# A change to a kernel

A Trainium2 kernel in raw Bass. Each change is traced through the code before it is run; then its result is given, and at the end why.

## The inputs

From the reference program:

~~~python
kernel_name = 'mk_adj_ffn_d1_adj_r2_e0c368'
~~~

The reference program's inputs, by name, type and shape:

~~~text
x: float32 [128, 64, 128]
adj: float32 [64, 64]
L0_gnn_W1: float32 [256, 128]
L0_gnn_b1: float32 [256]
L0_gnn_g1: float32 [256]
L0_gnn_be1: float32 [256]
L0_gnn_W2: float32 [128, 256]
L0_gnn_b2: float32 [128]
L0_gnn_g2: float32 [128]
L0_gnn_be2: float32 [128]
L0_ffn_router_w: float32 [8, 128]
L0_ffn_w1: float32 [8, 341, 128]
L0_ffn_w2: float32 [8, 128, 341]
L0_ffn_w3: float32 [8, 341, 128]
~~~

## The kernel

This version passes the check below. Parts that the changes do not touch are left out, as marked.

~~~python
import concourse.bass as bass
from concourse import mybir
from contextlib import ExitStack
P = 128
B, N, C = 128, 64, 128
TOK = B * N
T = TOK // P
GT = 4
GR = T // GT
GC = GT * P
QT = T // 4
HID = 256
HALVES = HID // P
E, TOPK, HF = 8, 2, 341
EPS = 1e-5
CHUNKS = (20, 32, 12)
RING = 8
UNIT = 2
UNITS = RING // UNIT
SLOTS = tuple(-(-(TOPK * nt + E - 1) // RING) * RING for nt in CHUNKS)
NS = sum(SLOTS)
ROW = C + 1
HA = 342
HB = 2 * HF - HA
PAD = 512 - HA
KC = 114
KJ = (KC, KC, HF - 2 * KC)
def build(nc, x, adj, gw1, gw2, gvec, rw, w13, w2, out):
    f32, f32r, i32 = mybir.dt.float32, mybir.dt.float32r, mybir.dt.int32
    ACT, ALU, AX = mybir.ActivationFunctionType, mybir.AluOpType, mybir.AxisListType.X
    ds = bass.ds
    V, S = nc.vector, nc.scalar
    chunk0 = [sum(CHUNKS[:c]) for c in range(len(CHUNKS))]
    slot0 = [sum(SLOTS[:c]) for c in range(len(CHUNKS))]
    NTX, NSX = max(CHUNKS), max(SLOTS)
    sent = [nc.dram_tensor(f"sent{c}", [s * P, ROW], f32, kind="Internal").ap() for c, s in enumerate(SLOTS)]
    back = [nc.dram_tensor(f"back{c}", [s * P, C], f32, kind="Internal").ap() for c, s in enumerate(SLOTS)]
    with ExitStack() as ctx:
        def sb(name, shape, dt=f32):
            return ctx.enter_context(nc.sbuf_tensor(name, shape, dt))
        def sem(name):
            return ctx.enter_context(nc.semaphore(name))
        xs = sb("xs", [P, T, C])
        big = sb("big", [P, 2 * TOK + T])
        hid = [big[:, h * TOK:(h + 1) * TOK] for h in range(HALVES)]
        gout = hid[0]
        zrow = big[:, TOK:TOK + T * ROW].rearrange("p (t r) -> p t r", r=ROW)
# ... lines 48 to 51 left out
        arena = sb("arena", [P, 2 * QT * C + 2 * GC + 2 * HF + 3 * C])
        at = [0]
        def part(n):
            at[0] += n
            return arena[:, at[0] - n:at[0]]
        fring = part(2 * QT * C).rearrange("p (t c) -> p t c", c=C)
        aggT = part(2 * GC).rearrange("p (b n) -> p b n", b=2)
        st13 = part(2 * HF)
        st2 = part(3 * C)
        at[0] = 0
        zslot = part(RING * ROW).rearrange("p (s r) -> p s r", r=ROW)
        lists_at = at[0]
        sil = part(2 * HF).rearrange("p (b n) -> p b n", b=2)
        hsl = part(2 * 3 * KC).rearrange("p (b n) -> p b n", b=2)
        ysl = part(RING * C).rearrange("p (s c) -> p s c", c=C)
        zTr = part(2 * GC).rearrange("p (b n) -> p b n", b=2)
        at[0] = lists_at
        first = part(E * NTX)
        ran = part(E * NTX + 1)
        tmp = [first, ran[:, 1:]] + [part(E * NTX) for _ in range(5)]
        so_e, slot_cmp = first[0:1, 0:NSX], arena[0:1, at[0] - 5 * E * NTX:at[0]]
        ident, ones = sb("ident", [P, P]), sb("ones", [P, P])
        blk, ahat = sb("blk", [P, P]), sb("ahat", [P, P])
        gw1s, gw2s = sb("gw1s", [P, HID]), sb("gw2s", [P, HALVES, C])
        vec, rws = sb("vec", [P, 9]), sb("rws", [P, E])
        b1, g1, be1 = vec[:, 0:2], vec[:, 2:4], vec[:, 4:6]
        b2, g2, be2 = vec[:, 6:7], vec[:, 7:8], vec[:, 8:9]
        zero = sb("zero", [P, ROW])
        st6 = sb("st6", [P, T, 6])
        hst = sb("hst", [P, HALVES, GR * 6])
        ost = sb("ost", [P, GR * 6])
        mean, rstd, nmr = sb("mean", [P, T]), sb("rstd", [P, T]), sb("nmr", [P, T])
        rv, rs, rt = sb("rv", [P, T]), sb("rs", [P, T]), sb("rt", [P, T])
        mv = sb("mv", [P, HALVES, 2])
# ... lines 86 to 89 left out
        gate2 = sb("gate2", [P, T])
# ... lines 91 to 93 left out
        sm = sb("sm", [P, 6, NTX])
        cnt = sb("cnt", [P, 4, E])
        cnti = sb("cnti", [P, 2, E], i32)
        before = sb("before", [P, P])
        ps = ctx.enter_context(nc.psum_tensor("ps", [P, 8, 512], f32))
# ... lines 99 to 116 left out
        dseq = sem("dseq")
        root_in, root_out = sem("root_in"), sem("root_out")
        adj_col, adj_sc, adj_T, adj_ok = sem("adj_col"), sem("adj_sc"), sem("adj_T"), sem("adj_ok")
        nmr_ok, f_act = sem("nmr_ok"), sem("f_act")
        f_ready, agg_mm, agg_ev = sem("f_ready"), sem("agg_mm"), sem("agg_ev")
        hid_mm, hid_ev = sem("hid_mm"), sem("hid_ev")
        bn1_ok, bn2_ok, relu_ok = sem("bn1_ok"), sem("bn2_ok"), sem("relu_ok")
        out_mm, out_ev, ostat = sem("out_mm"), sem("out_ev"), sem("ostat")
        bnout, outT_mm, x2_ok = sem("bnout"), sem("outT_mm"), sem("x2_ok")
        z_ok, zr_mm, zr_ev, logit_mm = sem("z_ok"), sem("zr_mm"), sem("zr_ev"), sem("logit_mm")
        ex_in, ex_out = sem("ex_in"), sem("ex_out")
        v2_ok, sel_ok, rank_mm = sem("v2_ok"), sem("sel_ok"), sem("rank_mm")
        routed, etab_ok = sem("routed"), sem("etab_ok")
        sent_k0, sent_k1 = [sem(f"sent_k0_{h}") for h in range(2)], sem("sent_k1")
        regate = sem("regate")
        slot_in = [sem(f"slot_in{u}") for u in range(UNITS)]
        slot_out = [sem(f"slot_out{u}") for u in range(UNITS)]
        zT_mm, zh_ok, zl_ok = sem("zT_mm"), sem("zh_ok"), sem("zl_ok")
        h13_mm, silu_ok, h_ok = sem("h13_mm"), sem("silu_ok"), sem("h_ok")
        hT_mm, hTh_ok, hTl_ok = sem("hT_mm"), sem("hTh_ok"), sem("hTl_ok")
        y_mm, y_lo, y_ev = sem("y_mm"), sem("y_lo"), sem("y_ev")
        got_k0, got_k1 = [sem(f"got_k0_{h}") for h in range(2)], sem("got_k1")
        stored = sem("stored")
        block = ctx.enter_context(nc.Block())
        @block.sync
        def _(sp):
            xv = x.rearrange("(t p) c -> p t c", p=P)
            def load_x(q):
                sp.dma_start(xs[:, q * QT:(q + 1) * QT, :], xv[:, q * QT:(q + 1) * QT, :]).then_inc(x_in[q], 16)
            sp.dma_start(blk[0:N, 0:N], adj).then_inc(adj_in, 16)
            sp.dma_start(blk[N:P, N:P], adj).then_inc(adj_in, 16)
            load_x(0)
            sp.dma_start(gw1s[:, :], gw1).then_inc(par_in, 16)
            sp.dma_start(vec[:, :], gvec).then_inc(par_in, 16)
            for q in range(1, 4):
                load_x(q)
            sp.dma_start(gw2s[:, :, :], gw2.rearrange("(h p) o -> p h o", p=P)).then_inc(par_in, 16)
            sp.dma_start(rws[:, :], rw).then_inc(par_in, 16)
            with sp.Fori(0, E) as e:
                sp.wait_ge(split, e * 4 + 1)
                sp.dma_start(st13, w13[:, ds(e * (2 * HF), 2 * HF)]).then_inc(stage13_in, 16)
                sp.dma_start(st2[0:KC, :].rearrange("p (j c) -> p j c", j=3)[:, 0:2, :],
                             w2[ds(e * HF, 2 * KC), :].rearrange("(j p) c -> p j c", p=KC)).then_inc(stage2_in, 16)
                sp.dma_start(st2[0:KJ[2], 2 * C:3 * C], w2[ds(e * HF + 2 * KC, KJ[2]), :]).then_inc(stage2_in, 16)
            def step(src, u, src_row, dst, dst_row, done):
                if done is not None:
                    sp.wait_ge(y_ev, done)
                if dst is not None:
                    sp.dma_start(dst[ds(dst_row, UNIT * P), :].rearrange("(s p) c -> p s c", p=P),
                                 ysl[:, UNIT * u:UNIT * u + UNIT, :]).then_inc(slot_out[u], 16)
                if src is not None:
                    sp.dma_start(zslot[:, UNIT * u:UNIT * u + UNIT, :],
                                 src[ds(src_row, UNIT * P), :].rearrange("(s p) c -> p s c", p=P)).then_inc(slot_in[u], 16)
            for c in range(len(CHUNKS)):
                sp.wait_ge(sent_k1, 16 * (chunk0[c] + CHUNKS[c]))
                for u in range(UNITS):
                    n = slot0[c] // UNIT + u
                    step(sent[c], u, u * UNIT * P,
                         back[c - 1] if c else None, (SLOTS[c - 1] - RING + u * UNIT) * P if c else None,
                         UNIT * (n - UNITS + 1) if c else None)
                with sp.Fori(1, SLOTS[c] // RING) as r:
                    for u in range(UNITS):
                        step(sent[c], u, r * (RING * P) + u * UNIT * P,
                             back[c], r * (RING * P) + (u * UNIT - RING) * P,
                             r * RING + (slot0[c] + u * UNIT - RING + UNIT))
            for u in range(UNITS):
                step(None, u, None, back[-1], (SLOTS[-1] - RING + u * UNIT) * P, NS - RING + (u + 1) * UNIT)
        @block.gpsimd
        def _(gp):
            gp.memset(blk[0:N, N:P], 0.0).then_inc(cleared, 1)
            gp.memset(blk[N:P, 0:N], 0.0).then_inc(cleared, 1)
            gp.wait_ge(cleared, 2)
            gp.memset(st2, 0.0).then_inc(split, 1)
            gp.memset(zero[:, :], 0.0).then_inc(consts, 1)
            gp.memset(ident[:, :], 0.0).then_inc(consts, 1)
            gp.memset(ones[:, :], 1.0).then_inc(consts, 1)
            gp.iota(revi[:, :], [[-1, E]], base=E, channel_multiplier=0).then_inc(consts, 1)
            gp.iota(soi, [[1, NSX]], base=0, channel_multiplier=0).then_inc(consts, 1)
            gp.wait_ge(consts, 5)
            gp.affine_select(out=ident[:, :], in_=ident[:, :], compare_op=ALU.not_equal, fill=1.0,
# ... lines 197 to 201 left out
            with gp.Fori(0, E) as e:
# ... lines 203 to 205 left out
                gp.wait_ge(split, e * 4 + 2)
                gp.tensor_tensor(w13s[:, lo], st13, w13s[:, hi].bitcast(f32), ALU.subtract).then_inc(split, 1)
                gp.wait_ge(stage2_in, e * 32 + 32)
                parts = w2s[:, ds(e * (6 * C), 6 * C)].rearrange("p (j b c) -> p j b c", j=3, b=2)
                raw = st2[0:KC, :].rearrange("p (j c) -> p j c", j=3)
                gp.tensor_copy(parts[:, :, 0, :], raw).then_inc(split, 1)
                gp.wait_ge(split, e * 4 + 4)
                gp.tensor_tensor(parts[:, :, 1, :], raw, parts[:, :, 0, :].bitcast(f32), ALU.subtract).then_inc(split, 1)
            for c, s in enumerate(SLOTS):
                gp.dma_start(sent[c].rearrange("(p s) r -> p s r", p=P),
                             zero[:, :].unsqueeze(1).broadcast_to([P, s, ROW])).then_inc(zeroed, 16)
            gp.wait_ge(zeroed, 16 * len(CHUNKS))
            halves = [((t0, t0 + nt // 2), (t0 + nt // 2, t0 + nt)) for t0, nt in zip(chunk0, CHUNKS)]
            done0, got0 = [0, 0], [0, 0]
            for c, nt in enumerate(CHUNKS):
                gp.wait_ge(routed, c + 1)
                for k in range(TOPK):
                    for h, (a, b) in enumerate(halves[c]):
                        if k:
                            gp.wait_ge(sent_k0[h], 16 * done0[h])
                            gp.tensor_copy(zrow[:, a:b, C], gate2[:, a:b]).then_inc(regate, 1)
                            gp.wait_ge(regate, 2 * c + h + 1)
                        else:
                            done0[h] += b - a
                        for t in range(a, b):
                            gp.indirect_dma_start(sent[c], bass.IndirectOffsetOnAxis(idx[k][:, t:t + 1], 0),
                                                  zrow[:, t, :], None).then_inc(sent_k1 if k else sent_k0[h], 16)
            ov = out.rearrange("(t p) c -> p t c", p=P)
            for c, nt in enumerate(CHUNKS):
                tiles = slice(chunk0[c], chunk0[c] + nt)
                for u in range(UNITS):
                    gp.wait_ge(slot_out[u], 16 * ((slot0[c] + SLOTS[c]) // RING))
                for k in range(TOPK):
                    for h, (a, b) in enumerate(halves[c]):
                        if k:
                            gp.wait_ge(got_k0[h], 16 * got0[h])
                        else:
                            got0[h] += b - a
                        for t in range(a, b):
                            gp.indirect_dma_start(xs[:, t, :], None, back[c],
                                                  bass.IndirectOffsetOnAxis(idx[k][:, t:t + 1], 0),
                                                  compute_op=ALU.add).then_inc(got_k1 if k else got_k0[h], 16)
                gp.wait_ge(got_k1, 16 * (chunk0[c] + nt))
                gp.dma_start(ov[:, tiles, :], xs[:, tiles, :]).then_inc(stored, 16)
            gp.wait_ge(stored, 16 * len(CHUNKS))
        @block.scalar
        def _(act):
            roots = [0]
            def root(cols):
                roots[0] += 1
                act.wait_ge(root_in, roots[0])
                S.activation(rs[:, cols], rv[:, cols], ACT.Sqrt).then_inc(root_out, 1)
            root(slice(0, 1))
            def ln_tile(g):
                if g >= 2 * QT // GT:
                    act.wait_ge(agg_mm, g - 2 * QT // GT + 1)
                t = g * GT + GT - 1
                S.activation(fring[:, t % (2 * QT), :], xs[:, t, :], ACT.Identity,
                             bias=nmr[:, t:t + 1], scale=rstd[:, t:t + 1]).then_inc(f_act, 1)
            def agg_out(g, b, first=False):
                act.wait_ge(agg_mm, g + 1)
                if not first:
                    act.wait_ge(hid_mm, g * 2 - 2)
                S.activation(aggT[:, b, :], psA[b], ACT.Copy).then_inc(agg_ev, 1)
            def hid_out(g, b):
                for h in range(HALVES):
                    act.wait_ge(hid_mm, g * 2 + (h + 1))
                    S.activation(hid[h][:, ds(g * GC, GC)], psH[b][:, h, :], ACT.Identity,
                                 bias=b1[:, h:h + 1]).then_inc(hid_ev, 1)
            G1 = QT // GT
            root(slice(0, QT))
            act.wait_ge(nmr_ok, 1)
            for g in range(G1):
                ln_tile(g)
            act.wait_ge(par_in, 64)
            for g in range(GR):
                if g == G1 - 1:
                    root(slice(QT, T))
                    act.wait_ge(nmr_ok, 2)
                    ln_tile(g + 1)
                    ln_tile(g + 2)
# ... lines 287 to 291 left out
                if G1 - 1 <= g < GR - 3:
                    ln_tile(g + 3)
            root(slice(0, 2))
            act.wait_ge(bn1_ok, 1)
            with act.Fori(0, GR) as g:
                for h in range(HALVES):
                    S.activation(hid[h][:, ds(g * GC, GC)], hid[h][:, ds(g * GC, GC)], ACT.Relu,
                                 bias=bnsh[:, h:h + 1], scale=bnsc[:, h:h + 1]).then_inc(relu_ok, 1)
            root(slice(0, 1))
            act.wait_ge(bn2_ok, 1)
            def bn_apply(c):
                with act.Fori(chunk0[c] // GT, (chunk0[c] + CHUNKS[c]) // GT) as g:
                    a = gout[:, ds(g * GC, GC)]
                    S.activation(a, a, ACT.Identity, bias=bnsh[:, 2:3], scale=bnsc[:, 2:3]).then_inc(bnout, 1)
            def zr_out(g):
                act.wait_ge(zr_mm, g + 1)
                if g >= 2:
                    act.wait_ge(logit_mm, g - 1)
                S.activation(zTr[:, g % 2, :], psZ[g % 2], ACT.Copy).then_inc(zr_ev, 1)
            def scales(c):
                root(slice(chunk0[c], chunk0[c] + CHUNKS[c]))
            bn_apply(0)
            bn_apply(1)
            scales(0)
            for c, nt in enumerate(CHUNKS):
                g0, g1 = chunk0[c] // GT, (chunk0[c] + nt) // GT
                act.wait_ge(nmr_ok, 2 + c + 1)
                for g in range(g0, g1):
                    for t in range(g * GT, (g + 1) * GT):
                        ins = S.activation(zrow[:, t, 0:C], xs[:, t, :], ACT.Identity,
                                           bias=nmr[:, t:t + 1], scale=rstd[:, t:t + 1])
                    ins.then_inc(z_ok, 1)
                    if g > g0:
                        zr_out(g - 1)
                    if g == g0 + 3 and c + 1 < len(CHUNKS):
                        scales(c + 1)
                zr_out(g1 - 1)
                if c + 2 < len(CHUNKS):
                    bn_apply(c + 2)
                act.wait_ge(ex_in, c + 1)
                S.activation(tmp[1][:, 0:E * nt], tmp[0][:, 0:E * nt], ACT.Exp).then_inc(ex_out, 1)
                act.wait_ge(v2_ok, c + 1)
                S.activation(sm[:, 3, 0:nt], sm[:, 2, 0:nt], ACT.Exp).then_inc(ex_out, 1)
            def z_hi(g, i):
                act.wait_ge(zT_mm, g + 1)
                S.activation(zTh[:, i % 2, :], psz, ACT.Copy).then_inc(zh_ok, 1)
            def silu(g, i):
                act.wait_ge(h13_mm, g + 1)
                S.activation(sil[:, i % 2, :], ps13[i % 2][:, 0:HF], ACT.Silu).then_inc(silu_ok, 1)
            def hT_hi(g, i):
                act.wait_ge(hT_mm, g + 1)
                S.activation(hTh[:, i % 2, :], psh, ACT.Copy).then_inc(hTh_ok, 1)
            def y_low(g, i, used):
                act.wait_ge(y_mm, g + 1)
                if used is not None and i % UNIT == 0:
                    act.wait_ge(slot_out[i // UNIT], used)
                S.activation(ysl[:, i, :], psy[i % 2][:, C:2 * C], ACT.Copy, scale=zslot[:, i, C:ROW]).then_inc(y_lo, 1)
            z_hi(0, 0)
# ... lines 350 to 373 left out
        def _(dve):
            seq, roots, seen = [0], [0], [0]
            def link(ins):
                seq[0] += 1
                ins.then_inc(dseq, 1)
                dve.wait_ge(dseq, seq[0])
            def stats(groups):
                seen[0] += groups
                dve.wait_ge(stat_ok, seen[0])
            def rsqrt(dst, cols):
                roots[0] += 1
                a = rv[:, cols]
                dve.wait_ge(root_out, roots[0])
                link(V.reciprocal(dst, rs[:, cols]))
                link(V.tensor_tensor(rt[:, cols], dst, dst, ALU.mult))
                link(V.tensor_tensor(rt[:, cols], rt[:, cols], a, ALU.mult))
                link(V.tensor_scalar(rt[:, cols], rt[:, cols], -0.5, 1.5, ALU.mult, ALU.add))
                link(V.tensor_tensor(dst, dst, rt[:, cols], ALU.mult))
            dve.wait_ge(consts, 9)
            dve.wait_ge(cleared, 2)
            dve.wait_ge(adj_in, 32)
            link(V.tensor_tensor(blk[:, :], blk[:, :], ident[:, :], ALU.add))
            V.tensor_reduce(deg[:, 0:1], blk[:, :], AX, ALU.add).then_inc(adj_sc, 1)
            link(V.tensor_tensor(ahat[:, :], blk[:, :], ident[:, :], ALU.mult))
            link(V.tensor_reduce(deg[:, 1:2], ahat[:, :], AX, ALU.add))
            link(V.tensor_tensor(deg[:, 2:3], deg[:, 0:1], deg[:, 1:2], ALU.subtract))
            dve.wait_ge(adj_col, 1)
            V.tensor_tensor(rv[:, 0:1], psA[0][:, 0:1], deg[:, 2:3], ALU.add).then_inc(root_in, 1)
            rsqrt(deg[:, 3:4], slice(0, 1))
            V.tensor_scalar(blk[:, :], blk[:, :], deg[:, 3:4], None, ALU.mult).then_inc(adj_sc, 1)
            dve.wait_ge(adj_T, 1)
            V.tensor_scalar(ahat[:, :], psA[1][:, 0:P], deg[:, 3:4], None, ALU.mult).then_inc(adj_ok, 1)
            def ln_stats(t0, n):
                cols = slice(t0, t0 + n)
                s = st6[:, cols, :]
                link(V.tensor_tensor(rs[:, cols], s[:, :, 1], s[:, :, 4], ALU.subtract))
                link(V.tensor_tensor(rt[:, cols], rs[:, cols], rs[:, cols], ALU.mult))
                link(V.tensor_tensor(mean[:, cols], s[:, :, 1], s[:, :, 4], ALU.add))
                link(V.tensor_scalar(mean[:, cols], mean[:, cols], 0.5, None, ALU.mult))
                link(V.tensor_tensor(rv[:, cols], s[:, :, 2], s[:, :, 5], ALU.add))
                link(V.tensor_scalar(rv[:, cols], rv[:, cols], 1.0 / C, EPS, ALU.mult, ALU.add))
                V.scalar_tensor_tensor(rv[:, cols], rt[:, cols], 0.25, rv[:, cols], ALU.mult, ALU.add).then_inc(root_in, 1)
            def ln_scales(t0, n):
                cols = slice(t0, t0 + n)
                ln_stats(t0, n)
                rsqrt(rstd[:, cols], cols)
                V.scalar_tensor_tensor(nmr[:, cols], mean[:, cols], -1.0, rstd[:, cols], ALU.mult, ALU.mult).then_inc(nmr_ok, 1)
            def x_stats(q):
                dve.wait_ge(x_in[q], 16)
                for t in range(q * QT, (q + 1) * QT):
                    ins = V.bn_stats(st6[:, t, :], xs[:, t, :])
                ins.then_inc(stat_ok, 1)
            def ln_group(g):
                if g >= 2 * QT // GT:
                    dve.wait_ge(agg_mm, g - 2 * QT // GT + 1)
                for t in range(g * GT, g * GT + GT - 1):
                    ins = V.tensor_scalar(fring[:, t % (2 * QT), :], xs[:, t, :],
                                          mean[:, t:t + 1], rstd[:, t:t + 1], ALU.subtract, ALU.mult)
                ins.then_inc(f_ready, 1)
            def hid_stats(g):
                for h in range(HALVES):
                    dve.wait_ge(hid_ev, g * 2 + h + 1)
                    ins = V.bn_stats(hst[:, h, g * 6:(g + 1) * 6], hid[h][:, g * GC:(g + 1) * GC])
                ins.then_inc(stat_ok, 1)
# ... lines 438 to 451 left out
            stats(GR)
            def bn_finish(n, gamma, beta, at, done):
                V.tensor_scalar(rv[:, 0:n], mv[:, 0:n, 1], EPS, None, ALU.add).then_inc(root_in, 1)
                rsqrt(rstd[:, 0:n], slice(0, n))
                link(V.tensor_tensor(bnsc[:, at:at + n], rstd[:, 0:n], gamma, ALU.mult))
                link(V.tensor_tensor(rt[:, 0:n], mv[:, 0:n, 0], bnsc[:, at:at + n], ALU.mult))
                V.tensor_tensor(bnsh[:, at:at + n], beta, rt[:, 0:n], ALU.subtract).then_inc(done, 1)
            for h in range(HALVES):
                link(V.bn_aggr(mv[:, h, :], hst[:, h, :]))
            bn_finish(2, g1, be1, 0, bn1_ok)
            def gout_out(g, b):
                dve.wait_ge(out_mm, g + 1)
                a = gout[:, ds(g * GC, GC)]
                V.tensor_scalar(a, psA[b], b2, None, ALU.add).then_inc(out_ev, 1)
                dve.wait_ge(out_ev, g + 1)
                V.bn_stats(ost[:, ds(g * 6, 6)], a).then_inc(stat_ok, 1)
            with dve.Fori(0, GR // 2) as j:
                gout_out(j * 2, 0)
# ... lines 470 to 473 left out
            def residuals(c):
                g0, g1 = chunk0[c] // GT, (chunk0[c] + CHUNKS[c]) // GT
                for g in range(g0, g1):
                    dve.wait_ge(outT_mm, g + 1)
                    a = xs[:, g * GT:(g + 1) * GT, :].rearrange("p t c -> p (t c)")
                    V.tensor_tensor(a, psT[g % 2], a, ALU.add).then_inc(x2_ok, 1)
                    if g > g0:
                        row_stats(g - 1)
                row_stats(g1 - 1)
                stats(1)
            def row_stats(g):
                dve.wait_ge(x2_ok, g + 1)
                for t in range(g * GT, (g + 1) * GT):
                    ins = V.bn_stats(st6[:, t, :], xs[:, t, :])
                if g + 1 in [(chunk0[c] + CHUNKS[c]) // GT for c in range(len(CHUNKS))]:
                    ins.then_inc(stat_ok, 1)
            def route(c):
                t0, nt, ns = chunk0[c], CHUNKS[c], SLOTS[c]
                n = E * nt
                et = lambda a: a.rearrange("p (e t) -> p e t", t=nt)
                te = lambda a: a.rearrange("p (e t) -> p t e", t=nt)
                over_e = lambda a: a.unsqueeze(1).broadcast_to([P, E, nt])
                over_t = lambda a: a.unsqueeze(2).broadcast_to([P, E, nt])
                mx, k1, v2, e2, den, s = (sm[:, i, 0:nt] for i in range(6))
                d, ex, key, m1, m2, both, pf = (a[:, 0:n] for a in tmp[:7])
                dve.wait_ge(logit_mm, (t0 + nt) // GT)
                lg = psL[c % 2][:, 0:n].rearrange("p (t e) -> p t e", e=E)
                link(V.tensor_reduce(mx, lg, AX, ALU.max))
                V.tensor_tensor(et(d), lg.rearrange("p t e -> p e t"), over_e(mx), ALU.subtract).then_inc(ex_in, 1)
                dve.wait_ge(ex_in, c + 1)
                link(V.scalar_tensor_tensor(et(key), et(d), 0.0, over_t(rev[:, :]), ALU.is_equal, ALU.mult))
                link(V.tensor_reduce(k1, te(key), AX, ALU.max))
                link(V.tensor_tensor(et(m1), over_t(rev[:, :]), over_e(k1), ALU.is_equal))
                link(V.scalar_tensor_tensor(pf, m1, -1e30, d, ALU.mult, ALU.add))
                V.tensor_reduce(v2, te(pf), AX, ALU.max).then_inc(v2_ok, 1)
                dve.wait_ge(v2_ok, c + 1)
                link(V.tensor_tensor(et(key), et(pf), over_e(v2), ALU.is_equal))
                link(V.tensor_tensor(et(key), et(key), over_t(rev[:, :]), ALU.mult))
                link(V.tensor_reduce(k1, te(key), AX, ALU.max))
                link(V.tensor_tensor(et(m2), over_t(rev[:, :]), over_e(k1), ALU.is_equal))
                V.tensor_tensor(both, m1, m2, ALU.add).then_inc(sel_ok, 1)
                dve.wait_ge(ex_out, 2 * c + 2)
                link(V.tensor_reduce(s, te(ex), AX, ALU.add))
                link(V.scalar_tensor_tensor(den, s, 1e-9, e2, ALU.mult, ALU.add))
                link(V.tensor_scalar(den, den, 1.0, None, ALU.add))
                link(V.reciprocal(den, den))
                link(V.tensor_scalar(zrow[:, t0:t0 + nt, C], den, 1.0, None, ALU.mult))
                link(V.tensor_tensor(gate2[:, t0:t0 + nt], e2, den, ALU.mult))
                rank, tot = psR[:, 0:n], psR[:, n:2 * n]
                cn, cum, off = (cnt[:, i, :] for i in range(3))
                ends = ran[:, 1:n + 1].rearrange("p (e t) -> p e t", t=nt)[:, :, nt - 1]
                starts = ran[:, 0:n].rearrange("p (e t) -> p e t", t=nt)[:, :, 0]
                dve.wait_ge(rank_mm, c + 1)
                link(V.tensor_tensor_scan(ran[:, 1:n + 1], ones[:, 0:1].broadcast_to([P, n]), tot, 0.0, ALU.mult, ALU.add))
                link(V.tensor_tensor(cn, ends, starts, ALU.subtract))
                link(V.tensor_scalar(cnti[:, 0, :], cn, float(P - 1), None, ALU.add))
                link(V.tensor_scalar(cnti[:, 1, :], cnti[:, 0, :], P.bit_length() - 1, None, ALU.arith_shift_right))
                link(V.tensor_tensor_scan(cum, ones[:, 0:E], cnti[:, 1, :], 0.0, ALU.mult, ALU.add))
                link(V.tensor_tensor(off, cum, cnti[:, 1, :], ALU.subtract))
                link(V.scalar_tensor_tensor(off, off, float(P), starts, ALU.mult, ALU.subtract))
                link(V.tensor_tensor(pf, rank, ran[:, 1:n + 1], ALU.add))
                link(V.tensor_tensor(et(pf), et(pf), over_t(off), ALU.add))
                with nc.allow_low_precision(reason="places are whole numbers below 2**24"):
                    for k, m in enumerate((m1, m2)):
                        link(V.tensor_tensor(key, m, pf, ALU.mult))
                        ins = V.tensor_reduce(idx[k][:, t0:t0 + nt], te(key), AX, ALU.add)
                        if k:
                            ins.then_inc(routed, 1)
                        else:
                            link(ins)
                dve.wait_ge(routed, c + 1)
                cmp = slot_cmp[:, 0:E * ns].rearrange("p (s e) -> p s e", e=E)
                link(V.tensor_tensor(cmp, so[0:1, 0:ns].unsqueeze(2).broadcast_to([1, ns, E]),
                                     cum[0:1, :].unsqueeze(1).broadcast_to([1, ns, E]), ALU.is_ge))
                link(V.tensor_reduce(so_e[:, 0:ns], cmp, AX, ALU.add))
                V.tensor_scalar(etab[0:1, slot0[c]:slot0[c] + ns], so_e[:, 0:ns], float(E - 1), None, ALU.min).then_inc(etab_ok, 1)
            link(V.memset(ran[:, 0:1], 0.0))
            residuals(0)
            ln_scales(0, CHUNKS[0])
            for c in range(len(CHUNKS)):
                if c + 1 < len(CHUNKS):
                    residuals(c + 1)
                    ln_scales(chunk0[c + 1], CHUNKS[c + 1])
                route(c)
            dve.wait_ge(etab_ok, len(CHUNKS))
            link(V.memset(hsl[:, :, HF:3 * KC], 0.0))
            def z_lo(g, i):
                dve.wait_ge(zh_ok, g + 1)
                V.tensor_tensor(zTl[:, i % 2, :], psz, zTh[:, i % 2, :].bitcast(f32), ALU.subtract).then_inc(zl_ok, 1)
            def gated(g, i):
                dve.wait_ge(silu_ok, g + 1)
                V.tensor_tensor(hsl[:, i % 2, 0:HF], ps13[i % 2][:, HF:2 * HF], sil[:, i % 2, :], ALU.mult).then_inc(h_ok, 1)
            def hT_lo(g, i):
                dve.wait_ge(hTh_ok, g + 1)
                V.tensor_tensor(hTl[:, i % 2, :], psh, hTh[:, i % 2, :].bitcast(f32), ALU.subtract).then_inc(hTl_ok, 1)
            def y_out(g, i):
                dve.wait_ge(y_lo, g + 1)
                V.scalar_tensor_tensor(ysl[:, i, :], psy[i % 2][:, 0:C], zslot[:, i, C:ROW], ysl[:, i, :],
                                       ALU.mult, ALU.add).then_inc(y_ev, 1)
            z_lo(0, 0)
            for g in range(RING):
# ... lines 575 to 597 left out
        def _(pe):
# ... lines 599 to 605 left out
            pe.wait_ge(par_in, 64)
            def agg(g, b, ring, first=False):
                pe.wait_ge(f_ready, g + 1)
                pe.wait_ge(f_act, g + 1)
                if not first:
                    pe.wait_ge(agg_ev, g - 1)
                for u in range(GT):
                    ins = mm(psA[b][:, u * P:(u + 1) * P], fring[:, ring + u, :], ahat[:, :], start=True, stop=True)
                ins.then_inc(agg_mm, 1)
            def hidden(g, b, first=False):
                pe.wait_ge(agg_ev, g + 1)
                if not first:
                    pe.wait_ge(hid_ev, g * 2 - 2)
                for h in range(HALVES):
                    mm(psH[b][:, h, :], gw1s[:, h * P:(h + 1) * P], aggT[:, b, :], start=True, stop=True).then_inc(hid_mm, 1)
# ... lines 621 to 625 left out
            def graph_out(g, b):
                pe.wait_ge(out_ev, g - 1)
                for h in range(HALVES):
                    pe.wait_ge(relu_ok, g * 2 + (h + 1))
                    ins = mm(psA[b], gw2s[:, h, :], hid[h][:, ds(g * GC, GC)], start=(h == 0), stop=(h == HALVES - 1))
                ins.then_inc(out_mm, 1)
            for g in range(2):
                pe.wait_ge(relu_ok, 2 * g + 2)
                for h in range(HALVES):
                    ins = mm(psA[g], gw2s[:, h, :], hid[h][:, g * GC:(g + 1) * GC], start=(h == 0), stop=(h == HALVES - 1))
                ins.then_inc(out_mm, 1)
            with pe.Fori(1, GR // 2) as j:
                graph_out(j * 2, 0)
                graph_out(j * 2 + 1, 1)
            def back_to_rows(g, b, first=False):
                pe.wait_ge(bnout, g + 1)
                if not first:
                    pe.wait_ge(x2_ok, g - 1)
                for u in range(GT):
                    ins = nc.tensor.transpose(psT[b][:, u * P:(u + 1) * P], gout[:, ds(g * GC + u * P, P)], ident[:, :])
                ins.then_inc(outT_mm, 1)
            def z_cols(g, b, first=False):
                pe.wait_ge(z_ok, g + 1)
                if not first:
                    pe.wait_ge(zr_ev, g - 1)
                for u in range(GT):
                    ins = nc.tensor.transpose(psZ[b][:, u * P:(u + 1) * P], zrow[:, g * GT + u, 0:C], ident[:, :])
                ins.then_inc(zr_mm, 1)
            def logits(g, b, c):
                pe.wait_ge(zr_ev, g + 1)
                for u in range(GT):
                    ins = mm(psL[c % 2][:, ds((g * GT + (u - chunk0[c])) * E, E)], zTr[:, b, u * P:(u + 1) * P],
                             rws[:, :], start=True, stop=True)
                ins.then_inc(logit_mm, 1)
            def rows(c):
                g0 = chunk0[c] // GT
                ng = CHUNKS[c] // GT
                for g in range(g0, g0 + ng):
                    back_to_rows(g, g % 2, g < 2)
            def ranks(c):
                n = E * CHUNKS[c]
                pe.wait_ge(sel_ok, c + 1)
                if c:
                    pe.wait_ge(routed, c)
                mm(psR[:, 0:n], before[:, :], tmp[5][:, 0:n], start=True, stop=True)
                mm(psR[:, n:2 * n], ones[:, :], tmp[5][:, 0:n], start=True, stop=True).then_inc(rank_mm, 1)
            rows(0)
            for c in range(len(CHUNKS)):
                g0, ng = chunk0[c] // GT, CHUNKS[c] // GT
                if c >= 1:
                    ranks(c - 1)
                if c + 1 < len(CHUNKS):
                    rows(c + 1)
                if c >= 2:
                    pe.wait_ge(routed, c - 1)
                for g in range(g0, g0 + ng):
                    z_cols(g, g % 2, g < 2)
                    if g > g0:
                        logits(g - 1, (g - 1) % 2, c)
                logits(g0 + ng - 1, (g0 + ng - 1) % 2, c)
            ranks(len(CHUNKS) - 1)
            pe.wait_ge(etab_ok, len(CHUNKS))
            pe.wait_ge(split, 4 * E + 1)
            def zT(g, i, turn, first=False):
                if not first:
                    pe.wait_ge(zl_ok, g)
                if i % UNIT == 0:
                    pe.wait_ge(slot_in[i // UNIT], turn)
                nc.tensor.transpose(psz, zslot[:, i, 0:C], ident[:, :]).then_inc(zT_mm, 1)
            def w13_at(e, part, c0, n):
                return w13s[:, ds(e * (4 * HF) + (part * 2 * HF + c0), n)]
            def w2_at(e, j, k):
                return w2s[0:k, ds(e * (6 * C) + j * 2 * C, 2 * C)]
            def h13(g, i, e):
                b = i % 2
                cols = ((ps13[b][:, 0:HA], 0, HA), (ps13[b][:, HA:2 * HF], HA, HB))
                for z, part, st, sp_ in ((zTh, 0, True, False), (zTh, 1, False, False), (zTl, 0, False, True)):
                    for o, c0, n in cols:
                        ins = mm(o, z[:, b, :], w13_at(e, part, c0, n), start=st, stop=sp_)
                ins.then_inc(h13_mm, 1)
            def hT(g, i, first=False):
                pe.wait_ge(h_ok, g + 1)
                if not first:
                    pe.wait_ge(hTl_ok, g)
                for j in range(3):
                    ins = nc.tensor.transpose(psh[:, j * P:(j + 1) * P], hsl[:, i % 2, j * KC:(j + 1) * KC], ident[:, :])
                ins.then_inc(hT_mm, 1)
            def y(g, i, e, first=False):
                if not first:
                    pe.wait_ge(y_ev, g - 1)
                for j, k in enumerate(KJ):
                    for h in (hTh, hTl):
                        ins = mm(psy[i % 2], h[0:k, i % 2, j * P:(j + 1) * P], w2_at(e, j, k),
                                 start=(j == 0 and h is hTh), stop=(j == 2 and h is hTl))
                ins.then_inc(y_mm, 1)
            def experts(g, n):
                return nc.values_load_multi_w_load_instructions(
                    etab[0:1, ds(g, n)], engines=(mybir.EngineType.PE,), min_val=0, max_val=E - 1,
                    skip_runtime_bounds_check_because="the table is clamped to E - 1 and counts from 0")[1]
            def addresses(e, e2):
                if e is not None:
                    for part in range(2):
                        for c0, n in ((0, HA), (HA, HB)):
                            pe.lower_ap(w13_at(e, part, c0, n))
                if e2 is not None:
                    for j, k in enumerate(KJ):
                        pe.lower_ap(w2_at(e2, j, k))
# ... lines 733 to 764 left out
def kernel(x, adj, L0_gnn_W1, L0_gnn_b1, L0_gnn_g1, L0_gnn_be1, L0_gnn_W2, L0_gnn_b2, L0_gnn_g2, L0_gnn_be2,
# ... lines 766 to 786 left out
    args = [nc.dram_tensor(k, v.shape, mybir.dt.from_np(v.dtype), kind="ExternalInput").ap() for k, v in arrays.items()]
    out = nc.dram_tensor("out_rows", (TOK, C), mybir.dt.float32, kind="ExternalOutput").ap()
# ... lines 789 to 792 left out
~~~

## The check

Each version is built for the chip and then run in the instruction-level simulator with its race detector on. The run must end, and the outputs must be finite and agree with the reference within bounds. A version can fail by a data race, a semaphore race, a deadlock, NaN or inf, wrong values, a read of memory that it has not written, or a refusal by the build. The simulator fills memory that was never written with NaN and refuses most reads of bytes that still belong to an earlier tile.

## Change 1, to the kernel above

~~~diff
--- before.py
+++ after.py
@@ -66,10 +66,9 @@
         ysl = part(RING * C).rearrange("p (s c) -> p s c", c=C)
         zTr = part(2 * GC).rearrange("p (b n) -> p b n", b=2)
         at[0] = lists_at
-        first = part(E * NTX)
+        tmp = [part(E * NTX) for _ in range(7)]
+        so_e, slot_cmp = tmp[0][0:1, 0:NSX], arena[0:1, at[0] - 5 * E * NTX:at[0]]
         ran = part(E * NTX + 1)
-        tmp = [first, ran[:, 1:]] + [part(E * NTX) for _ in range(5)]
-        so_e, slot_cmp = first[0:1, 0:NSX], arena[0:1, at[0] - 5 * E * NTX:at[0]]
         ident, ones = sb("ident", [P, P]), sb("ones", [P, P])
         blk, ahat = sb("blk", [P, P]), sb("ahat", [P, P])
         gw1s, gw2s = sb("gw1s", [P, HID]), sb("gw2s", [P, HALVES, C])
@@ -123,6 +122,7 @@
         bn1_ok, bn2_ok, relu_ok = sem("bn1_ok"), sem("bn2_ok"), sem("relu_ok")
         out_mm, out_ev, ostat = sem("out_mm"), sem("out_ev"), sem("ostat")
         bnout, outT_mm, x2_ok = sem("bnout"), sem("outT_mm"), sem("x2_ok")
+        z_dve = sem("z_dve")
         z_ok, zr_mm, zr_ev, logit_mm = sem("z_ok"), sem("zr_mm"), sem("zr_ev"), sem("logit_mm")
         ex_in, ex_out = sem("ex_in"), sem("ex_out")
         v2_ok, sel_ok, rank_mm = sem("v2_ok"), sem("sel_ok"), sem("rank_mm")
@@ -181,6 +181,12 @@
                              r * RING + (slot0[c] + u * UNIT - RING + UNIT))
             for u in range(UNITS):
                 step(None, u, None, back[-1], (SLOTS[-1] - RING + u * UNIT) * P, NS - RING + (u + 1) * UNIT)
+            ov = out.rearrange("(t p) c -> p t c", p=P)
+            for c, nt in enumerate(CHUNKS):
+                sp.wait_ge(got_k1, 16 * (chunk0[c] + nt))
+                tiles = slice(chunk0[c], chunk0[c] + nt)
+                sp.dma_start(ov[:, tiles, :], xs[:, tiles, :]).then_inc(stored, 16)
+            sp.wait_ge(stored, 16 * len(CHUNKS))
         @block.gpsimd
         def _(gp):
             gp.memset(blk[0:N, N:P], 0.0).then_inc(cleared, 1)
@@ -230,9 +236,7 @@
                         for t in range(a, b):
                             gp.indirect_dma_start(sent[c], bass.IndirectOffsetOnAxis(idx[k][:, t:t + 1], 0),
                                                   zrow[:, t, :], None).then_inc(sent_k1 if k else sent_k0[h], 16)
-            ov = out.rearrange("(t p) c -> p t c", p=P)
             for c, nt in enumerate(CHUNKS):
-                tiles = slice(chunk0[c], chunk0[c] + nt)
                 for u in range(UNITS):
                     gp.wait_ge(slot_out[u], 16 * ((slot0[c] + SLOTS[c]) // RING))
                 for k in range(TOPK):
@@ -245,9 +249,6 @@
                             gp.indirect_dma_start(xs[:, t, :], None, back[c],
                                                   bass.IndirectOffsetOnAxis(idx[k][:, t:t + 1], 0),
                                                   compute_op=ALU.add).then_inc(got_k1 if k else got_k0[h], 16)
-                gp.wait_ge(got_k1, 16 * (chunk0[c] + nt))
-                gp.dma_start(ov[:, tiles, :], xs[:, tiles, :]).then_inc(stored, 16)
-            gp.wait_ge(stored, 16 * len(CHUNKS))
         @block.scalar
         def _(act):
             roots = [0]
@@ -300,8 +301,8 @@
             root(slice(0, 1))
             act.wait_ge(bn2_ok, 1)
             def bn_apply(c):
-                with act.Fori(chunk0[c] // GT, (chunk0[c] + CHUNKS[c]) // GT) as g:
-                    a = gout[:, ds(g * GC, GC)]
+                for g in range(chunk0[c] // GT, (chunk0[c] + CHUNKS[c]) // GT):
+                    a = gout[:, g * GC:(g + 1) * GC]
                     S.activation(a, a, ACT.Identity, bias=bnsh[:, 2:3], scale=bnsc[:, 2:3]).then_inc(bnout, 1)
             def zr_out(g):
                 act.wait_ge(zr_mm, g + 1)
@@ -310,6 +311,11 @@
                 S.activation(zTr[:, g % 2, :], psZ[g % 2], ACT.Copy).then_inc(zr_ev, 1)
             def scales(c):
                 root(slice(chunk0[c], chunk0[c] + CHUNKS[c]))
+            def exps(c):
+                act.wait_ge(ex_in, c + 1)
+                S.activation(tmp[1][:, 0:E * CHUNKS[c]], tmp[0][:, 0:E * CHUNKS[c]], ACT.Exp).then_inc(ex_out, 1)
+                act.wait_ge(v2_ok, c + 1)
+                S.activation(sm[:, 3, 0:CHUNKS[c]], sm[:, 2, 0:CHUNKS[c]], ACT.Exp).then_inc(ex_out, 1)
             bn_apply(0)
             bn_apply(1)
             scales(0)
@@ -317,21 +323,20 @@
                 g0, g1 = chunk0[c] // GT, (chunk0[c] + nt) // GT
                 act.wait_ge(nmr_ok, 2 + c + 1)
                 for g in range(g0, g1):
-                    for t in range(g * GT, (g + 1) * GT):
+                    for t in range(g * GT, (g + 1) * GT - 1):
                         ins = S.activation(zrow[:, t, 0:C], xs[:, t, :], ACT.Identity,
                                            bias=nmr[:, t:t + 1], scale=rstd[:, t:t + 1])
                     ins.then_inc(z_ok, 1)
                     if g > g0:
                         zr_out(g - 1)
-                    if g == g0 + 3 and c + 1 < len(CHUNKS):
+                    if c and g == g0 + 1:
+                        exps(c - 1)
+                    if c + 1 < len(CHUNKS) and g == g0 + min(g1 - g0 - 1, CHUNKS[c + 1] // GT + 2 * (c > 0)):
                         scales(c + 1)
                 zr_out(g1 - 1)
                 if c + 2 < len(CHUNKS):
                     bn_apply(c + 2)
-                act.wait_ge(ex_in, c + 1)
-                S.activation(tmp[1][:, 0:E * nt], tmp[0][:, 0:E * nt], ACT.Exp).then_inc(ex_out, 1)
-                act.wait_ge(v2_ok, c + 1)
-                S.activation(sm[:, 3, 0:nt], sm[:, 2, 0:nt], ACT.Exp).then_inc(ex_out, 1)
+            exps(len(CHUNKS) - 1)
             def z_hi(g, i):
                 act.wait_ge(zT_mm, g + 1)
                 S.activation(zTh[:, i % 2, :], psz, ACT.Copy).then_inc(zh_ok, 1)
@@ -512,13 +517,6 @@
                 link(V.tensor_reduce(k1, te(key), AX, ALU.max))
                 link(V.tensor_tensor(et(m2), over_t(rev[:, :]), over_e(k1), ALU.is_equal))
                 V.tensor_tensor(both, m1, m2, ALU.add).then_inc(sel_ok, 1)
-                dve.wait_ge(ex_out, 2 * c + 2)
-                link(V.tensor_reduce(s, te(ex), AX, ALU.add))
-                link(V.scalar_tensor_tensor(den, s, 1e-9, e2, ALU.mult, ALU.add))
-                link(V.tensor_scalar(den, den, 1.0, None, ALU.add))
-                link(V.reciprocal(den, den))
-                link(V.tensor_scalar(zrow[:, t0:t0 + nt, C], den, 1.0, None, ALU.mult))
-                link(V.tensor_tensor(gate2[:, t0:t0 + nt], e2, den, ALU.mult))
                 rank, tot = psR[:, 0:n], psR[:, n:2 * n]
                 cn, cum, off = (cnt[:, i, :] for i in range(3))
                 ends = ran[:, 1:n + 1].rearrange("p (e t) -> p e t", t=nt)[:, :, nt - 1]
@@ -533,6 +531,13 @@
                 link(V.scalar_tensor_tensor(off, off, float(P), starts, ALU.mult, ALU.subtract))
                 link(V.tensor_tensor(pf, rank, ran[:, 1:n + 1], ALU.add))
                 link(V.tensor_tensor(et(pf), et(pf), over_t(off), ALU.add))
+                dve.wait_ge(ex_out, 2 * c + 2)
+                link(V.tensor_reduce(s, te(ex), AX, ALU.add))
+                link(V.scalar_tensor_tensor(den, s, 1e-9, e2, ALU.mult, ALU.add))
+                link(V.tensor_scalar(den, den, 1.0, None, ALU.add))
+                link(V.reciprocal(den, den))
+                link(V.tensor_scalar(zrow[:, t0:t0 + nt, C], den, 1.0, None, ALU.mult))
+                link(V.tensor_tensor(gate2[:, t0:t0 + nt], e2, den, ALU.mult))
                 with nc.allow_low_precision(reason="places are whole numbers below 2**24"):
                     for k, m in enumerate((m1, m2)):
                         link(V.tensor_tensor(key, m, pf, ALU.mult))
@@ -548,12 +553,17 @@
                 link(V.tensor_reduce(so_e[:, 0:ns], cmp, AX, ALU.add))
                 V.tensor_scalar(etab[0:1, slot0[c]:slot0[c] + ns], so_e[:, 0:ns], float(E - 1), None, ALU.min).then_inc(etab_ok, 1)
             link(V.memset(ran[:, 0:1], 0.0))
+            def pair_rows(c):
+                ln_scales(chunk0[c], CHUNKS[c])
+                for t in range(chunk0[c] + GT - 1, chunk0[c] + CHUNKS[c], GT):
+                    V.tensor_scalar(zrow[:, t, 0:C], xs[:, t, :], mean[:, t:t + 1], rstd[:, t:t + 1],
+                                    ALU.subtract, ALU.mult).then_inc(z_dve, 1)
             residuals(0)
-            ln_scales(0, CHUNKS[0])
+            pair_rows(0)
             for c in range(len(CHUNKS)):
                 if c + 1 < len(CHUNKS):
                     residuals(c + 1)
-                    ln_scales(chunk0[c + 1], CHUNKS[c + 1])
+                    pair_rows(c + 1)
                 route(c)
             dve.wait_ge(etab_ok, len(CHUNKS))
             link(V.memset(hsl[:, :, HF:3 * KC], 0.0))
@@ -646,6 +656,7 @@
                 ins.then_inc(outT_mm, 1)
             def z_cols(g, b, first=False):
                 pe.wait_ge(z_ok, g + 1)
+                pe.wait_ge(z_dve, g + 1)
                 if not first:
                     pe.wait_ge(zr_ev, g - 1)
                 for u in range(GT):
@@ -657,11 +668,6 @@
                     ins = mm(psL[c % 2][:, ds((g * GT + (u - chunk0[c])) * E, E)], zTr[:, b, u * P:(u + 1) * P],
                              rws[:, :], start=True, stop=True)
                 ins.then_inc(logit_mm, 1)
-            def rows(c):
-                g0 = chunk0[c] // GT
-                ng = CHUNKS[c] // GT
-                for g in range(g0, g0 + ng):
-                    back_to_rows(g, g % 2, g < 2)
             def ranks(c):
                 n = E * CHUNKS[c]
                 pe.wait_ge(sel_ok, c + 1)
@@ -669,20 +675,25 @@
                     pe.wait_ge(routed, c)
                 mm(psR[:, 0:n], before[:, :], tmp[5][:, 0:n], start=True, stop=True)
                 mm(psR[:, n:2 * n], ones[:, :], tmp[5][:, 0:n], start=True, stop=True).then_inc(rank_mm, 1)
-            rows(0)
+            for g in range(CHUNKS[0] // GT):
+                back_to_rows(g, g % 2, g < 2)
             for c in range(len(CHUNKS)):
-                g0, ng = chunk0[c] // GT, CHUNKS[c] // GT
-                if c >= 1:
-                    ranks(c - 1)
-                if c + 1 < len(CHUNKS):
-                    rows(c + 1)
+                g0, g1 = chunk0[c] // GT, (chunk0[c] + CHUNKS[c]) // GT
+                ahead = range(g1, g1 + CHUNKS[c + 1] // GT) if c + 1 < len(CHUNKS) else []
                 if c >= 2:
                     pe.wait_ge(routed, c - 1)
-                for g in range(g0, g0 + ng):
+                for j, g in enumerate(range(g0, g1)):
+                    new = list(ahead)[j:j + 1] if c == 0 or j < 2 else list(ahead)[j - 2:j - 1] if j >= 4 else []
+                    for n in new:
+                        back_to_rows(n, n % 2)
                     z_cols(g, g % 2, g < 2)
                     if g > g0:
                         logits(g - 1, (g - 1) % 2, c)
-                logits(g0 + ng - 1, (g0 + ng - 1) % 2, c)
+                    if c and j == 1:
+                        ranks(c - 1)
+                for n in list(ahead)[(g1 - g0) - (2 if c else 0):]:
+                    back_to_rows(n, n % 2)
+                logits(g1 - 1, (g1 - 1) % 2, c)
             ranks(len(CHUNKS) - 1)
             pe.wait_ge(etab_ok, len(CHUNKS))
             pe.wait_ge(split, 4 * E + 1)
~~~

### Trace

1. The diff in order:
 - `tmp` becomes seven parts, and `ran` gets its own 257 columns after them.
 - New semaphore `z_dve`.
 - The three stores and the `stored` wait move from gpsimd to sync, with the `got_k1` waits.
 - `bn_apply` is unrolled.
 - ACT writes three of four z rows per group. `exps(c-1)` moves into chunk c, and `scales(c+1)` moves.
 - The softmax gate block in `route` moves below the rank arithmetic.
 - `pair_rows` makes the fourth z row on DVE, and `z_cols` waits on `z_dve`.
 - PE interleaves `back_to_rows` with `z_cols`, and `ranks(c-1)` follows j == 1.

2. Arena columns. The size is 4096+1024+682+384 = 6186 and `lists_at` = 8*129 = 1032. The seven parts end at 1032+1792 = 2824, and `ran` is 2824..3081. `slot_cmp` is taken before `ran`, so it is 1544..2824, which is `tmp[2]` to `tmp[6]`. It needs at most 8*72 = 576 columns. `so_e` needs 72 of 256. `zTr` starts at 1032+682+684+1024 = 3422, so live `zTr` is clear of 3081. `st13` starts at 5120. `ysl` (2398..3422) overlaps `ran`, but y work starts only after PE's `etab_ok` wait of 3, behind the last `ran` read. The `fring` bytes are dead: DVE has passed the `out_mm` waits. Column 0 of `ran` is set by the memset and no list covers it.

3. Does separating `ex` from `ran` leave the moved gate block safe? The scan may now run beside ACT's Exp on different bytes. `wait_ge(ex_out, 2 * c + 2)` stands before `tensor_reduce(s, te(ex)...)` and before the write of `so_e` into `tmp[0]`. It also precedes the next route's writes of `d` and `v2`. ACT's next write of `ex` waits `ex_in` c+2, issued after the linked reduce. `zrow[..., C]` and `gate2` are linked before `routed`, which gpsimd awaits.

4. PE order by hand. Chunk groups are 0..4, 5..12, 13..15.
 - First: 0..4 go back to rows. At c=0, j=0..4 adds 5..9, and the tail slice [5:] adds 10, 11, 12.
 - c=1: j=0 gives 13, j=1 gives 14, j=4 gives `ahead[2:3]` = 15, j=5..7 give empty slices, and the tail [6:] is empty.
 - c=2: none.
 Each group occurs once, in order, so the `outT_mm` counts hold.

5. Is there a cycle at c=0? ACT's `scales(1)` falls at g=0+min(4,8)=4, after `zr_out(3)`, with `zr_ev` = 4. PE can then run `z_cols(4)` (needs `zr_ev` 3), `logits(3)` (needs 4) and groups 10..12 (need `x2_ok` 9, 10, 11). DVE completes `residuals(1)` and posts `root_in`. Only `logits(4)` needs `zr_ev` 5, and it is behind group 12. `bnout` reached 13 through `bn_apply(0)` and `(1)`. The order closes.

6. Middle, c=1. `bn_apply(2)` raises `bnout` to 16 before ACT enters chunk 1. Group 14 needs `x2_ok` 13, which is exactly the total of `residuals(1)`. `route(0)` needs `logit_mm` 5, given by the end of c=0. DVE posts `ex_in`, `v2_ok` and `sel_ok` without ACT. It then waits `rank_mm` 1, from `ranks(0)` after `logits(5)`. That needs `zr_ev` 6, which ACT posts before `exps(0)`. Group 15 needs `x2_ok` 14, the first step of `residuals(2)` after `route(0)`. `scales(2)` is at g=5+min(7,5)=10. By then group 15, at j=4 (g=9), is already ahead of everything that awaits ACT.

7. Last, c=2. PE waits `routed` 1. `route(1)` needs `logit_mm` 13, and `ranks(1)` comes at g=14 with `sel_ok` 2. ACT's `exps(1)` is also at g=14, after `zr_out(13)`. `ranks(2)` and `exps(2)` end the queues. No cycle appears.

8. `pair_rows`: tiles 3, 7, ..., 63 give 5+8+3 = 16 increments, one per group. `mean` and `rstd` are linked before the read, and `xs` was awaited through `x2_ok`. The value (x-mean)*rstd equals ACT's form. `zrow` lies over `hid[1]`, whose PE reads ended under the DVE `out_mm` waits. The scatter reads the row after `routed`, and that follows z_dve -> z_cols -> logits -> `logit_mm`. The operands are SBUF and one quadrant start. ACT's `ins` is the third tile, and its counter still gives one `z_ok` per group.

9. Does the new PE order bring a bank conflict? The psum views are in omitted lines. The former order already let `z_cols(0)` and `(1)` write `psZ` while DVE read both `psT` views, let logits run beside `psZ` reads, and let logits run beside `psR` reads. A shared bank in those pairs would already have been a conflict, as the Trainium skill states for two engines on one bank and quadrant (PSUM page). New is `logits(5)` writing `psL[1]` while `route(0)` may still read `psL[0]`; formerly `ranks(0)` stood between. Whether these two views have separate banks is in omitted lines. The printed totals leave room: four banks for `psT` and `psZ`, one for `psR`, and three left. `psL[0]` is protected at c=2 by `routed` 1.

10. Stores on sync. gpsimd no longer stops on `got_k1` between chunks. Sync waits for 320, 832 and 1024. Could chunk 1's k=1 gathers fill the count of 320 while a chunk 0 gather is unfinished? They follow chunk 0's on the same software queue, with no wait on `got_k1` between. The Trainium skill (DMA page) warns that DMAs in flight sharing one semaphore can meet such a wait early. In the printed code, `sent_k1` has the same structure: gpsimd DMAs of successive chunks, no intervening wait on it, and sync waiting for 320 and then 832. That second wait is reached late, when chunk 2 may have posted. The check accepted that form, which is evidence about the detector rather than a proof of safety.

11. Other parts of the move: each k=1 gather still waits its `got_k0[h]`, chunk tiles in `xs` are disjoint, and `stored` is now incremented and awaited (48) by sync alone. Sync's last y steps precede its first `got_k1` wait, so `slot_out` reaches gpsimd without a cycle. `ov` is defined in sync and no longer used by gpsimd.

12. Weighing: lists, gates, the z split and all counters close. The remaining risks are the shared count `got_k1` (a semaphore race if the detector is strict) and the bank placement of `psL`. The riskiest new access is sync's read of `xs`, held by `sp.wait_ge(got_k1, 16 * (chunk0[c] + nt))`, a form that `sent_k1` already uses. The forecast is a pass.

Verdict before the run: it passes the check (chance of passing: 77 in 100).

### Result

The version passed the check.

## Why change 1 passed

A near version failed with a data race:

~~~text
RaceCondition: Single-core race (core 0)
WRITE(arena) without proper synchronization with prior op WRITE(arena) which is Activation instruction #147, but this WRITE is only synchronized with Activation instructions through #146.
Prior Instruction I-1484 : ACT Activation wait:S[ex_in]>=1 out=[dt.float32@arena_set+1289:[[6186, 128], [1, 160]]] in=[dt.float32@arena_set+1032:[[6186, 128], [1, 160]], 0, 1, 0] func=ActivationFunctionType.Exp  update:S[ex_out]++1
[cut]
~~~

From that version to this one:

~~~diff
--- before.py
+++ after.py
@@ -67,8 +67,7 @@
         zTr = part(2 * GC).rearrange("p (b n) -> p b n", b=2)
         at[0] = lists_at
-        first = part(E * NTX)
+        tmp = [part(E * NTX) for _ in range(7)]
+        so_e, slot_cmp = tmp[0][0:1, 0:NSX], arena[0:1, at[0] - 5 * E * NTX:at[0]]
         ran = part(E * NTX + 1)
-        tmp = [first, ran[:, 1:]] + [part(E * NTX) for _ in range(5)]
-        so_e, slot_cmp = first[0:1, 0:NSX], arena[0:1, at[0] - 5 * E * NTX:at[0]]
         ident, ones = sb("ident", [P, P]), sb("ones", [P, P])
         blk, ahat = sb("blk", [P, P]), sb("ahat", [P, P])
~~~

The change moves `dve.wait_ge(ex_out, 2 * c + 2)` and the gate arithmetic below the rank arithmetic. `tensor_tensor_scan(ran[:, 1:n + 1], ...)` therefore no longer waits for ACT's Exp into `tmp[1]`.

What keeps this right is `tmp = [part(E * NTX) for _ in range(7)]`, with `ran = part(E * NTX + 1)` after it. `tmp[1]` then holds arena columns 1288 to 1543, and `ran` holds 2824 to 3080.

The near version kept `tmp = [first, ran[:, 1:]]`. There `first` starts at 1032 and `ran` at 1288, so `tmp[1]` starts at 1289. The message shows exactly this: an Exp reading at 1032 and writing 160 columns (8 * 20, chunk 0) at 1289 under `ex_in>=1`. The later write is unnamed; it is likely the scan of `route(0)`.

Its `rank_mm` wait does not help. `ranks(0)` needs `logits(5)`, and so `zr_ev` 6, which ACT posts before `exps(0)`. In the kernel before the change the columns were shared too, but the `ex_out` wait stood before the scan. The deciding rule comes from the message and the code: two writers of the same columns on different engines need a wait that covers the earlier one.

On a chip. No chip run of this version is shown, and a pass in the simulator leaves that open.

The trace in hindsight. The forecast was right. Step 3 decided it, on the columns of step 2: it asks whether separating `ex` from `ran` makes the moved block safe, and closes it with `wait_ge(ex_out, 2 * c + 2)`.
One false remark, in step 6: group 15 "is already ahead of everything that awaits ACT". `z_cols(5)` to `z_cols(8)` come first and wait `z_ok` 6 to 9, and group 15 itself waits `bnout` 16. ACT posts all of these before `scales(2)` at g = 10, so the finding stands.
Step 9 rested on left-out bank views. It also passed over `z_cols(5)` beside the `psL[0]` reads. The pass settles both for this checker only.
Step 10's shared `got_k1` count passed the checker. No chip run of it is shown.

To carry over. When a wait is moved later past other instructions, list every buffer those instructions read or write and compare its columns with what the awaited engine is still reading or writing. Two names may be views of one scratch area.
